# A change to a kernel

A Trainium2 kernel in raw Bass. Each change is traced through the code before it is run; then its result is given, and at the end why.

## The inputs

The reference program's inputs, by name, type and shape:

~~~text
x: float32 [128, 128, 128]
adj: float32 [128, 128, 128]
nodemask: float32 [128, 128]
L0_gnn_W1: float32 [5, 128, 256]
L0_gnn_b1: float32 [5, 256]
L0_gnn_W2: float32 [5, 256, 128]
L0_gnn_b2: float32 [5, 128]
L0_gnn_fusion_w: float32 [5]
L1_gnn_Wq: float32 [128, 128]
L1_gnn_Wk: float32 [128, 128]
L1_gnn_Wv: float32 [128, 128]
L1_gnn_Wo: float32 [128, 128]
L1_gnn_bo: float32 [128]
L2_gnn_W: float32 [128, 128]
L2_gnn_b: float32 [128]
L3_gnn_weight: float32 [5, 128, 128]
L3_gnn_w_ih: float32 [384, 128]
L3_gnn_w_hh: float32 [384, 128]
L3_gnn_b_ih: float32 [384]
L3_gnn_b_hh: float32 [384]
~~~

## The kernel

This version passes the check below. Parts that the changes do not touch are left out, as marked.

~~~python
from contextlib import ExitStack
import concourse.bass as bass
from concourse import mybir
F32 = mybir.dt.float32
ALU = mybir.AluOpType
ACT = mybir.ActivationFunctionType
AX_X = mybir.AxisListType.X
P = 128
GB = 4
NG = 2
W = GB * P
HEADS, DH = 8, 16
NN, NS = 25, 32
GROUPS = [list(range(25)), [0, 1, 2, 3, 4, 5, 6, 7, 8], [0, 9, 10, 11, 12, 13, 14],
          [6, 7, 8, 12, 13, 14], [3, 4, 5, 9, 10, 11]]
NK = len(GROUPS)
LAYERS = 5
LN_EPS, ADJ_EPS = 1e-5, 1e-6
SCALE = float(DH) ** -0.5
PER = dict(
    l0_prep=10 * NG, l0_pow=NG, y_mm=NG, y_t=NG, w1_mm=2 * NG, hid_t=2 * NG, z_mm=2 * NG, z_lo=NG, z_hi=NG,
    o_mm=NG, o_relu=NG, fused=2 * NG, fused_mm=NG, y1=NG,
    ln1=3 * NG, ln1_pow=NG, ln2=3 * NG, ln2_pow=NG, ln3=3 * NG, ln3_pow=NG, x1=NG, x2=NG,
    adjt_mm=NG, adj_t=NG, adj_te=NG, x1t_mm=NG, x1_t=NG, x1_b=NG, k_mm=NG, q_mm=NG, v_mm=NG, k_t=NG, q_t=NG, v_p=NG,
    s_mm=GB * NG, s_max=GB * NG, s_neg=GB * NG, e_act=2 * GB * NG, et_mm=2 * GB * NG, p_t=2 * GB * NG,
    av_mm=GB * NG, o_t=2 * NG, u_mm=2 * NG, den=2 * NG, o_n=2 * NG, ont_mm=2 * NG, on_t=2 * NG, wo_mm=2 * NG, y2=2 * NG,
    deg=3 * NG, deg_pow=NG, dinv=NG, x2t_mm=NG, x2_t=NG, t_mm=NG, t_b=NG, t_d=NG, a_mm=NG, a_relu=NG, y3=NG,
)
PER_GRU = dict(
    a_bin=1, x3=1, x3t_mm=1, h_first=1, h_mm=LAYERS - 1, h_tok=LAYERS - 1,
    agg_mm=LAYERS, agg_t=LAYERS, r_mm=LAYERS, hn_mm=LAYERS, in_mm=LAYERS, zg_mm=LAYERS,
    r_act=LAYERS, u_act=LAYERS, n_act=LAYERS, z_act=LAYERS, rv=LAYERS, rw=LAYERS, hd=LAYERS, he=LAYERS, h_new=LAYERS,
    f_mm=1, y4=1, ln4=3, ln4_pow=1, x4=1,
)
LAG = 3
def attention_steps(half):
    at = (1, half)
    out = [(*at, "x1", 0, 2), (*at, "x1_t", 0, 2), (*at, "qkv", 0, 7)]
    for b in range(GB):
        out += [(*at, "s", b, 4), (*at, "t", b, 3)]
        if b == 2:
            out += [(*at, "on", 0, 2), (*at, "wo", 0, 1)]
        out += [(*at, "a", b, 1)]
        if b == 1:
            out += [(*at, "u", 0, 1)]
    return out + [(*at, "u", 1, 2), (*at, "on", 1, 2), (*at, "wo", 1, 2)]
def first_third_steps(half):
    last, new = (2 - half, 1 - half), (1 - half, 1 - half)
    return [(*new, "l0_prep", 0, 1), (*last, "x2", 0, 3), (*last, "x2_t", 0, 2), (*last, "l2_t", 0, 4), (*last, "l2_agg", 0, 3),
            (*new, "l0_y", 0, 2), (*new, "l0_hid", 0, 3), (*new, "l0_hid", 1, 3), (*new, "l0_z", 0, 2), (*new, "l0_z", 1, 2),
            (*new, "l0_out", 0, 2), (*new, "adj_t", 0, 2), (*new, "l0_add", 0, 3)]
def gated_steps(half):
    this, other = (2, half), (3 - half, 1 - half)
    out = [(*this, "begin", 0, 5)]
    for at, layer in ((this, 0), (other, 3), (this, 1), (other, 4), (this, 2)):
        out += [(*at, kind, layer, t) for kind, t in
                (("turn", 1), ("agg", 2), ("r", 2), ("hn", 1), ("in", 1), ("z", 2))]
    return out + [(*other, "end", 0, 2)]
def body_steps():
    out = []
    for half in range(NG):
        timed = []
        for n, (thread, steps) in enumerate((("A", attention_steps(half)), ("B", first_third_steps(half)), ("R", gated_steps(half)))):
            total, at = sum(s[-1] for s in steps), 0
            for s in steps:
                timed.append((at / total, n, len(timed), thread, s[:-1]))
                at += s[-1]
        out += [(thread, *s) for _, _, _, thread, s in sorted(timed)]
    return out
BODY = body_steps()
SLOTS = [(g, k) for thread, _, g, kind, k in BODY if kind == "agg"]
BEFORE = {slot: SLOTS[n - 1] for n, slot in enumerate(SLOTS)}
LAG_OF = {(g, k): lag for thread, lag, g, kind, k in BODY if kind == "agg"}
SLOT_BEFORE_END = {g: SLOTS[(SLOTS.index((g, LAYERS - 1)) + 1)] for g in range(NG)}
def gnn_stack_kernel(nc, x, adj, nodemask, W1, b1, W2, b2, fusion_w, Wq, Wk, Wv, Wo, bo, L2W, L2b,
                     Wl, w_ih, w_hh, b_ih, b_hh, out):
    NB = x.shape[0]
    ITERS = NB // (GB * NG)
    with ExitStack() as ctx:
        def sb(name, shape, dt=F32):
            return ctx.enter_context(nc.sbuf_tensor(name, shape, dt))
        def sem(name):
            return ctx.enter_context(nc.semaphore(name))
        S = {name: sem(name) for name in PER}
        SG = {name: [sem(f"{name}_g{g}") for g in range(NG)] for name in PER_GRU}
        consts_ready, w_in, w_prep, w_mm, w_evac = (sem(n) for n in ("consts_ready", "w_in", "w_prep", "w_mm", "w_evac"))
        wait_over = sem("wait_over")
        w_exp, w_pool = sem("w_exp"), sem("w_pool")
        x_in = [sem(f"x_in{g}") for g in range(NG)]
# ... lines 90 to 94 left out
        def wait(eng, name, it, k):
            eng.wait_ge(S[name], it * PER[name] + k)
        def wait_g(eng, name, g, it, k):
            eng.wait_ge(SG[name][g], it * PER_GRU[name] + k)
        def passed(eng):
            eng.sem_inc(wait_over, 1)
        def program(eng, steps):
            def iteration(it, some):
                for thread, lag, g, kind, k in BODY:
                    if not some or 0 <= it - lag < ITERS:
                        steps(it - lag, g, kind, k)
            for it in range(LAG):
                iteration(it, True)
            with eng.Fori(LAG, ITERS) as it:
                iteration(it, False)
            for it in range(ITERS, ITERS + LAG):
                iteration(it, True)
        ident = sb("ident", [P, P])
# ... lines 113 to 120 left out
        whn = sb("whn", [P, P])
        comp = sb("comp", [P, LAYERS, 3 * P])
        W1s = sb("W1s", [P, NK, 2 * P])
        W2s = sb("W2s", [P, NK, 2, P])
# ... lines 125 to 164 left out
        x1b = [sb("x1b", [P, GB, P])] * NG
        x2 = [sb("x2", [P, GB, P])] * NG
        y2 = [sb(f"y2_{g}", [P, GB, P]) for g in range(NG)]
        y3 = [sb(f"y3_{g}", [P, GB, P]) for g in range(NG)]
# ... lines 169 to 184 left out
        deg = [sb(f"deg_{g}", [P, GB]) for g in range(NG)]
# ... lines 186 to 188 left out
        dinv = [sb(f"dinv_{g}", [P, GB]) for g in range(NG)]
        t_b = sb("t_b", [P, GB, P])
        t_d = sb("t_d", [P, GB, P])
        a_r = sb("a_r", [P, GB, P])
        x3 = [sb(f"x3_{g}", [P, GB, P]) for g in range(NG)]
        a_bin = [sb(f"a_bin_{g}", [P, GB, P]) for g in range(NG)]
        hT = [sb(f"hT_{g}", [P, W]) for g in range(NG)]
# ... lines 196 to 208 left out
        def bank(name):
            return ctx.enter_context(nc.psum_tensor(name, [P, 512], F32))
        S0, S1, M0, M1, M2, RT, RA, RB = (bank(n) for n in ("S0", "S1", "M0", "M1", "M2", "RT", "RA", "RB"))
        def cols(t):
            return t[:, :, :].rearrange("p b d -> p (b d)")
        def per_graph(v):
            return v.unsqueeze(2).broadcast_to([P, GB, P])
        xr = x.rearrange("b n d -> n b d")
        ar = adj.rearrange("b n m -> n b m")
        outr = out.rearrange("b n d -> n b d")
        WEIGHT_DMAS = 5 + 1 + 1 + 1 + 1 + 1 + 2 + 4 + 2 + 1
        block = ctx.enter_context(nc.Block())
        @block.sync
        def _(sp):
            for i, w in enumerate((Wq, Wk, Wv, Wo, L2W)):
                sp.dma_start(stage[:, i, :], w).then_inc(w_in, 16)
            sp.dma_start(stage[:, WHH:WHH + 3, :], w_hh.rearrange("(c p) d -> p c d", p=P)).then_inc(w_in, 16)
            sp.dma_start(stage[:, WIH:WIH + 3, :], w_ih.rearrange("(c p) d -> p c d", p=P)).then_inc(w_in, 16)
            sp.dma_start(stage[:, WL:WL + LAYERS, :], Wl.rearrange("l c d -> c l d")).then_inc(w_in, 16)
            sp.dma_start(stage[:, MASK, :], nodemask).then_inc(w_in, 16)
            sp.dma_start(W1s[:, :, :], W1.rearrange("g d e -> d g e")).then_inc(w_in, 16)
            for h in range(2):
                sp.dma_start(W2s[:, :, h, :], W2[:, h * P:(h + 1) * P, :].rearrange("g e d -> e g d")).then_inc(w_in, 16)
            sp.wait_ge(w_pool, 1)
            sp.dma_start(stage[0:10, BIAS, :], b1.rearrange("g (h p) -> (g h) p", p=P)).then_inc(w_in, 16)
            sp.dma_start(stage[10:15, BIAS, :], b2).then_inc(w_in, 16)
            sp.dma_start(stage[15:18, BIAS, :], b_ih.rearrange("(c p) -> c p", p=P)).then_inc(w_in, 16)
            sp.dma_start(stage[18:21, BIAS, :], b_hh.rearrange("(c p) -> c p", p=P)).then_inc(w_in, 16)
            sp.dma_start(bo_row[:, :], bo.partition_broadcast(P)).then_inc(w_in, 16)
            sp.dma_start(l2b_row[:, :], L2b.partition_broadcast(P)).then_inc(w_in, 16)
            sp.dma_start(fw[:, :], fusion_w.partition_broadcast(P)).then_inc(w_in, 16)
            def load(g, it, again):
                b0 = it * (NG * GB) + g * GB
                for b in range(GB):
                    if again and b == 0:
                        wait(sp, "y_mm", it - 1, g + 1)
                    sp.dma_start(adjc[g][NS * b:NS * b + NS, :], adj[bass.ds(b0 + b, 1), 0:NS, 0:NS].rearrange("a n d -> (a n) d"))\
                        .then_inc(small_in[g], 16)
                    sp.dma_start(xs[g][NS * b:NS * b + NS, :], x[bass.ds(b0 + b, 1), 0:NS, :].rearrange("a n d -> (a n) d"))\
                        .then_inc(small_in[g], 16)
                if g:
                    wait(sp, "adj_t", it, g)
                    wait(sp, "deg", it, 3 * g)
                elif again:
                    wait(sp, "adj_t", it - 1, NG)
                    wait(sp, "deg", it - 1, 3 * NG)
                sp.dma_start(adjn[g][:, :, :], ar[:, bass.ds(b0, GB), :]).then_inc(adj_in[g], 16)
                if again:
                    wait(sp, "x1", it - 1, g + 1)
                sp.dma_start(xin[g][:, :, :], xr[:, bass.ds(b0, GB), :]).then_inc(x_in[g], 16)
            def load_again(g, it, again):
                b0 = it * (NG * GB) + g * GB
                if again:
                    wait_g(sp, "a_bin", g, it - 1, 1)
                sp.dma_start(adjr[g][:, :, :], ar[:, bass.ds(b0, GB), :]).then_inc(adjr_in[g], 16)
            def spread_keys(g, it):
                wait(sp, "k_t", it, g + 1)
                for h in range(HEADS):
                    r = slice(DH * h, DH * h + DH)
                    sp.dma_start(km[g][r, :, h, :], kT[g][r, :, :]).then_inc(km_in[g], 16)
            def store(g, it):
                b0 = it * (NG * GB) + g * GB
                wait_g(sp, "x4", g, it, 1)
                sp.dma_start(outr[:, bass.ds(b0, GB), :], x4[g][:, :, :]).then_inc(out_done[g], 16)
            ORDER = [(1, 0, "keys"), (0, 0, "load"), (2, 1, "again"), (3, 0, "store"),
                     (1, 1, "keys"), (0, 1, "load"), (1, 0, "again"), (3, 1, "store")]
            def iteration(it, some):
                for lag, g, what in ORDER:
                    if some and not 0 <= it - lag < ITERS:
                        continue
                    n = it - lag
                    again = not (some and n == 0)
                    if what == "keys":
                        spread_keys(g, n)
                    elif what == "load":
                        load(g, n, again)
                    elif what == "again":
                        load_again(g, n, again)
                    else:
                        store(g, n)
            for g in range(NG):
                sp.sem_inc(out_done[g], 16)
            for it in range(LAG):
                iteration(it, True)
            with sp.Fori(LAG, ITERS) as it:
                iteration(it, False)
            for it in range(ITERS, ITERS + LAG + 1):
                iteration(it, True)
            for g in range(NG):
                sp.wait_ge(out_done[g], 16 * (ITERS + 1))
        @block.gpsimd
        def _(pool):
            n = [0]
            def after(ins):
                n[0] += 1
                ins.then_inc(w_pool, 1)
                pool.wait_ge(w_pool, n[0])
# ... lines 306 to 310 left out
            for c, nodes in enumerate(GROUPS):
                a = 0
                while a < len(nodes):
                    b = a
                    while b + 1 < len(nodes) and nodes[b + 1] == nodes[b] + 1:
                        b += 1
                    pool.memset(member[:, c, nodes[a]:nodes[b] + 1], 1.0)
# ... lines 318 to 322 left out
            def root(v, r):
                return pool.tensor_tensor(r[:, :], v[:, :], half_neg[:, 0:GB], ALU.pow)
            def steps(it, g, kind, k):
                if kind == "l0_prep":
                    wait(pool, "l0_prep", it, 10 * g + 5)
                    pool.tensor_tensor(pow0[:, :], deg0_s[:, :], half_neg[:, :], ALU.pow).then_inc(S["l0_pow"], 1)
                elif kind == "l0_add":
                    wait(pool, "ln1", it, 3 * g + 3)
                    root(ve[g][0], rs[g][0]).then_inc(S["ln1_pow"], 1)
                elif kind == "adj_t":
                    wait(pool, "deg", it, 3 * g + 3)
                    root(deg_s[g], deg_p[g]).then_inc(S["deg_pow"], 1)
                elif kind == "x1":
                    wait(pool, "adj_t", it, g + 1)
                    passed(pool)
                    pool.tensor_scalar(cols(adjTe[g]), cols(adjT[g]), 1.0, ADJ_EPS, ALU.mult, ALU.add).then_inc(S["adj_te"], 1)
                elif kind == "x1_t":
                    wait(pool, "x1", it, g + 1)
                    pool.tensor_tensor(x1b[g][:, :, :], x1[g][:, :, :], bo_row[:, :].unsqueeze(1).broadcast_to([P, GB, P]), ALU.add)\
                        .then_inc(S["x1_b"], 1)
                elif kind == "wo" and k == 1:
                    wait(pool, "ln2", it, 3 * g + 3)
                    root(ve[g][1], rs[g][1]).then_inc(S["ln2_pow"], 1)
                elif kind == "l2_t":
                    wait(pool, "t_b", it, g + 1)
                    wait(pool, "dinv", it, g + 1)
                    pool.tensor_tensor(t_d[:, :, :], t_b[:, :, :], per_graph(dinv[g][:, :]), ALU.mult).then_inc(S["t_d"], 1)
                elif kind == "l2_agg":
                    wait(pool, "ln3", it, 3 * g + 3)
                    root(ve[g][2], rs[g][2]).then_inc(S["ln3_pow"], 1)
                elif kind == "z":
                    wait_g(pool, "n_act", g, it, k + 1)
                    pool.tensor_tensor(hd[g][:, :], hT[g][:, :], nn[g][:, :], ALU.subtract).then_inc(SG["hd"][g], 1)
                elif kind == "end":
                    wait_g(pool, "ln4", g, it, 3)
                    root(ve4[g], rs4[g]).then_inc(SG["ln4_pow"][g], 1)
            program(pool, steps)
        @block.scalar
        def _(act):
# ... lines 362 to 364 left out
            def steps(it, g, kind, k):
                n = GB * g + k
                if kind == "l0_y":
                    wait(act, "y_mm", it, g + 1)
                    act.activation(y_t[:, :, :, :].rearrange("p k b n -> p (k b n)"), M2[:, 0:NK * GB * NN], ACT.Copy).then_inc(S["y_t"], 1)
                elif kind == "l0_hid":
                    wait(act, "w1_mm", it, 2 * g + k + 1)
                    for c in range(NK):
# ... lines 373 to 375 left out
                    ins.then_inc(S["hid_t"], 1)
                elif kind == "l0_z" and k == 1:
                    wait(act, "z_mm", it, 2 * g + 2)
                    act.activation(z_s[:, NK - 1, :], M2[:, 0:P], ACT.Copy).then_inc(S["z_hi"], 1)
                elif kind == "l0_out":
                    wait(act, "o_mm", it, g + 1)
                    for c in range(NK):
                        ins = act.activation(o_r[:, c, :, :].rearrange("p b n -> p (b n)"), M2[:, c * GB * NN:(c + 1) * GB * NN],
                                             ACT.Relu, bias=fusion_b2[:, c:c + 1], scale=fusion[:, c:c + 1])
                    ins.then_inc(S["o_relu"], 1)
                elif kind == "adj_t":
                    wait(act, "adjt_mm", it, g + 1)
                    act.activation(cols(adjT[g]), M2[:, :], ACT.Copy).then_inc(S["adj_t"], 1)
                elif kind == "x1_t":
                    wait(act, "x1t_mm", it, g + 1)
# ... lines 391 to 394 left out
                elif kind == "s":
                    wait(act, "s_neg", it, n + 1)
                    for h in range(HEADS):
                        S_ = S0 if h < GB else S1
                        ins = act.activation(e_s[:, h, :], S_[:, (h % GB) * P:(h % GB + 1) * P], ACT.Exp,
                                             bias=s_ng[:, h:h + 1], scale=SCALE)
                        if h % GB == GB - 1:
                            ins.then_inc(S["e_act"], 1)
                elif kind == "a" and k % 2:
                    wait(act, "av_mm", it, n + 1)
                    act.activation(o_ts[:, :, :, :].rearrange("p a h q -> p (a h q)"), M0[:, :], ACT.Copy).then_inc(S["o_t"], 1)
# ... lines 406 to 408 left out
                elif kind == "x2_t":
                    wait(act, "x2t_mm", it, g + 1)
                    act.activation(cols(x2T[g]), M2[:, :], ACT.Copy).then_inc(S["x2_t"], 1)
                elif kind == "begin":
                    wait_g(act, "x3t_mm", g, it, 1)
# ... lines 414 to 430 left out
        def _(dve):
            n = [0]
            def after(ins):
                n[0] += 1
                ins.then_inc(w_prep, 1)
                dve.wait_ge(w_prep, n[0])
# ... lines 437 to 462 left out
            ins.then_inc(w_evac, 1)
            def moments(at, y, st, m, v):
                for b in range(GB):
                    ins = dve.bn_stats(st[:, b, :], y[:, b, :])
                at(ins, 1)
                passed(dve)
                for b in range(GB):
                    ins = dve.bn_aggr(m[:, b, :], st[:, b, :])
                at(ins, 2)
                at(dve.tensor_scalar(v[:, :], m[:, :, 1], LN_EPS, None, ALU.add), 3)
            def front_norm(it, g, j, y):
                name = f"ln{j}"
                def at(ins, k):
                    ins.then_inc(S[name], 1)
                    if k < 3:
                        wait(dve, name, it, 3 * g + k)
                moments(at, y, stats[j - 1], mv[g][j - 1], ve[g][j - 1])
            def last_norm(it, g):
                def at(ins, k):
                    ins.then_inc(SG["ln4"][g], 1)
                    if k < 3:
                        wait_g(dve, "ln4", g, it, k)
                moments(at, y4[g], stats4[g], mv4[g], ve4[g])
            def normalise(o, y, m, r):
                for b in range(GB):
                    ins = dve.tensor_scalar(o[:, b, :], y[:, b, :], m[:, b, 0:1], r[:, b:b + 1], ALU.subtract, ALU.mult)
                return ins
            def steps(it, g, kind, k):
                n = GB * g + k
                if kind == "l0_prep":
                    done = [10 * g]
                    def then(ins):
                        done[0] += 1
                        ins.then_inc(S["l0_prep"], 1)
                        wait(dve, "l0_prep", it, done[0])
                    dve.wait_ge(small_in[g], (it + 1) * (16 * 2 * GB))
                    then(dve.tensor_tensor(a_i[:, :], adjc[g][:, :], ident_small[:, :], ALU.add))
# ... lines 500 to 513 left out
                    then(ins)
                elif kind == "l0_z" and k == 0:
                    wait(dve, "z_mm", it, 2 * g + 1)
                    dve.tensor_copy(z_s[:, 0:GB, :].rearrange("p k d -> p (k d)"), M2[:, :]).then_inc(S["z_lo"], 1)
                elif kind == "l0_out":
                    wait(dve, "o_relu", it, g + 1)
                    dve.tensor_tensor(o_m[:, :, :, :], o_r[:, :, :, :],
                                      member[:, :, 0:NN].unsqueeze(2).broadcast_to([P, NK, GB, NN]), ALU.mult).then_inc(S["fused"], 1)
                    wait(dve, "fused", it, 2 * g + 1)
                    dve.tensor_reduce(f_t[:, :], o_m[:, :, :, :].rearrange("p k b n -> p (b n) k"), AX_X, ALU.add)\
                        .then_inc(S["fused"], 1)
                elif kind == "l0_add":
                    dve.wait_ge(x_in[g], (it + 1) * 16)
                    wait(dve, "fused_mm", it, g + 1)
                    dve.tensor_tensor(xin[g][0:NN, :, :].rearrange("p b d -> p (b d)"), M2[0:NN, :],
                                      xin[g][0:NN, :, :].rearrange("p b d -> p (b d)"), ALU.add).then_inc(S["y1"], 1)
                    wait(dve, "y1", it, g + 1)
                    front_norm(it, g, 1, xin[g])
                elif kind == "adj_t":
                    dve.wait_ge(adj_in[g], (it + 1) * 16)
                    dve.tensor_reduce(deg[g][:, :], adjn[g][:, :, :], AX_X, ALU.add).then_inc(S["deg"], 1)
                    wait(dve, "deg", it, 3 * g + 1)
                    dve.tensor_scalar(deg_z[g][:, :], deg[g][:, :], 0.0, None, ALU.is_equal).then_inc(S["deg"], 1)
                    wait(dve, "deg", it, 3 * g + 2)
                    dve.tensor_tensor(deg_s[g][:, :], deg[g][:, :], deg_z[g][:, :], ALU.add).then_inc(S["deg"], 1)
                elif kind == "x1":
                    wait(dve, "ln1_pow", it, g + 1)
                    normalise(x1[g], xin[g], mv[g][0], rs[g][0]).then_inc(S["x1"], 1)
                elif kind == "x2":
                    wait(dve, "ln2_pow", it, g + 1)
                    normalise(x2[g], y2[g], mv[g][1], rs[g][1]).then_inc(S["x2"], 1)
                    wait(dve, "deg_pow", it, g + 1)
                    dve.scalar_tensor_tensor(dinv[g][:, :], deg[g][:, :], 0.0, deg_p[g][:, :], ALU.not_equal, ALU.mult)\
# ... lines 547 to 573 left out
                elif kind == "wo":
# ... lines 575 to 578 left out
                    if k == 1:
                        wait(dve, "y2", it, 2 * g + 2)
                        front_norm(it, g, 2, y2[g])
                elif kind == "l2_t":
                    wait(dve, "t_mm", it, g + 1)
                    dve.tensor_tensor(t_b[:, :, :], M2[:, :].rearrange("p (b d) -> p b d", b=GB),
                                      l2b_row[:, :].unsqueeze(1).broadcast_to([P, GB, P]), ALU.add).then_inc(S["t_b"], 1)
                elif kind == "l2_agg":
                    wait(dve, "a_mm", it, g + 1)
                    wait(dve, "x2", it, g + 1)
                    dve.scalar_tensor_tensor(a_r[:, :, :], M2[:, :].rearrange("p (b d) -> p b d", b=GB), 0.0,
                                             per_graph(dinv[g][:, :]), ALU.max, ALU.mult).then_inc(S["a_relu"], 1)
                    wait(dve, "a_relu", it, g + 1)
                    dve.tensor_tensor(cols(y3[g]), cols(a_r), cols(x2[g]), ALU.add).then_inc(S["y3"], 1)
                    wait(dve, "y3", it, g + 1)
                    front_norm(it, g, 3, y3[g])
                elif kind == "begin":
                    dve.wait_ge(adjr_in[g], (it + 1) * 16)
                    dve.tensor_scalar(cols(a_bin[g]), cols(adjr[g]), 0.0, None, ALU.not_equal).then_inc(SG["a_bin"][g], 1)
                    wait(dve, "ln3_pow", it, g + 1)
                    normalise(x3[g], y3[g], mv[g][2], rs[g][2]).then_inc(SG["x3"][g], 1)
                elif kind == "agg":
                    wait_g(dve, "agg_mm", g, it, k + 1)
                    dve.tensor_copy(agg[g][:, :], RT[:, :]).then_inc(SG["agg_t"][g], 1)
                elif kind == "hn":
                    wait_g(dve, "r_act", g, it, k + 1)
                    wait_g(dve, "u_act", g, it, k + 1)
                    dve.scalar_tensor_tensor(un[g][:, :], tr[g][:, :], 1.0, un[g][:, :], ALU.add, ALU.mult).then_inc(SG["rv"][g], 1)
                elif kind == "in":
                    wait_g(dve, "rv", g, it, k + 1)
                    wait_g(dve, "in_mm", g, it, k + 1)
                    dve.tensor_tensor(tr[g][:, :], RA[:, :], un[g][:, :], ALU.add).then_inc(SG["rw"][g], 1)
                elif kind == "z":
                    wait_g(dve, "hd", g, it, k + 1)
                    wait_g(dve, "z_act", g, it, k + 1)
                    dve.scalar_tensor_tensor(hd[g][:, :], tz[g][:, :], 1.0, hd[g][:, :], ALU.add, ALU.mult).then_inc(SG["he"][g], 1)
                    wait_g(dve, "he", g, it, k + 1)
                    dve.scalar_tensor_tensor(hT[g][:, :], hd[g][:, :], 0.5, nn[g][:, :], ALU.mult, ALU.add).then_inc(SG["h_new"][g], 1)
                elif kind == "end":
                    wait_g(dve, "f_mm", g, it, 1)
                    for b in range(GB):
                        in_graph = wT[:, MASK, bass.ds(it * (NG * GB) + g * GB + b, 1)]
                        ins = dve.scalar_tensor_tensor(y4[g][:, b, :], RT[:, b * P:(b + 1) * P], in_graph,
                                                       x3[g][:, b, :], ALU.mult, ALU.add)
                    ins.then_inc(SG["y4"][g], 1)
                    wait_g(dve, "y4", g, it, 1)
# ... lines 625 to 630 left out
        def _(pe):
            def turn(o, i, rows=P):
                return pe.transpose(o, i, ident[0:rows, 0:rows])
            pe.wait_ge(consts_ready, 1)
            pe.wait_ge(w_in, 16 * WEIGHT_DMAS)
            banks = [S0, S1, M0, M1, RT]
            for i in range(18):
                ins = turn(banks[i // 4][:, (i % 4) * P:(i % 4 + 1) * P], stage[:, i, :])
                if i % 4 == 3 or i == 17:
                    ins.then_inc(w_mm, 1)
            pe.wait_ge(w_evac, 5)
            for i in range(LAYERS):
                pe.matmul([RA, RB, M2, S0, S1][i][:, 0:3 * P], wT[:, WL + i, :], wT[:, WIH:WIH + 3, :].rearrange("p c f -> p (c f)"),
                          start=True, stop=True).then_inc(w_mm, 1)
            pe.wait_ge(w_evac, 7)
            def gate(o, l, c, w, g, last):
                if c is not None:
                    ins = pe.matmul(o[:, :], comp[:, l, c * P:(c + 1) * P], agg[g][:, :], start=True, stop=w is None)
                if w is not None:
                    ins = pe.matmul(o[:, :], w, hT[g][:, :], start=c is None, stop=True)
                ins.then_inc(SG[last][g], 1)
            def slot_before(name, it, g, k):
                g2, k2 = BEFORE[g, k]
                back = LAG_OF[g2, k2] - LAG_OF[g, k] + (SLOTS.index((g, k)) == 0)
                if not (isinstance(it, int) and not 0 <= it - back < ITERS):
                    wait_g(pe, name, g2, it - back, k2 + 1)
            def steps(it, g, kind, k):
                n = GB * g + k
                if kind == "l0_y":
                    wait(pe, "l0_prep", it, 10 * g + 10)
                    pe.wait_ge(small_in[g], (it + 1) * (16 * 2 * GB))
                    if not (isinstance(it, int) and it == 0):
                        wait(pe, "a_relu", it - 1, g + 1)
                    elif g:
                        wait(pe, "y1", it, g)
                    pe.matmul(M2[:, 0:NK * GB * NN], xs[g][:, :], nat[:, :, :, :].rearrange("p k b n -> p (k b n)"),
                              start=True, stop=True).then_inc(S["y_mm"], 1)
                elif kind == "l0_hid":
                    if k == 0:
                        wait(pe, "y_t", it, g + 1)
                    else:
                        wait(pe, "hid_t", it, 2 * g + 1)
                    for c in range(NK):
                        ins = pe.matmul(M2[:, c * GB * NN:(c + 1) * GB * NN], W1s[:, c, k * P:(k + 1) * P],
                                        y_t[:, c, :, :].rearrange("p b n -> p (b n)"), start=True, stop=True)
                    ins.then_inc(S["w1_mm"], 1)
                elif kind == "l0_z":
                    if k == 0:
                        wait(pe, "hid_t", it, 2 * g + 2)
                    else:
                        wait(pe, "z_lo", it, g + 1)
                    for c in (range(GB) if k == 0 else [NK - 1]):
                        for h in range(2):
                            ins = pe.matmul(M2[:, (c % GB) * P:(c % GB + 1) * P], hid_t[:, h, c, :, :].rearrange("p b n -> p (b n)"),
                                            W2s[:, c, h, :], start=(h == 0), stop=(h == 1))
                    ins.then_inc(S["z_mm"], 1)
                elif kind == "l0_out":
                    wait(pe, "z_hi", it, g + 1)
                    for c in range(NK):
                        ins = pe.matmul(M2[:, c * GB * NN:(c + 1) * GB * NN], z_s[:, c, :],
                                        nat[:, c, :, :].rearrange("p b n -> p (b n)"), start=True, stop=True)
                    ins.then_inc(S["o_mm"], 1)
                elif kind == "adj_t":
                    pe.wait_ge(adj_in[g], (it + 1) * 16)
                    wait(pe, "o_relu", it, g + 1)
                    for q in range(GB):
                        ins = turn(M2[:, q * P:(q + 1) * P], adjn[g][:, q, :])
                    ins.then_inc(S["adjt_mm"], 1)
                elif kind == "l0_add":
                    wait(pe, "fused", it, 2 * g + 2)
                    wait(pe, "adj_t", it, g + 1)
                    for q in range(GB):
                        ins = pe.matmul(M2[0:NN, q * P:(q + 1) * P], f_t[:, q * NN:(q + 1) * NN], ident[:, :], start=True, stop=True)
                    ins.then_inc(S["fused_mm"], 1)
                elif kind == "x1_t":
                    wait(pe, "x1", it, g + 1)
                    for q in range(GB):
                        ins = turn(M0[:, q * P:(q + 1) * P], x1[g][:, q, :])
                    ins.then_inc(S["x1t_mm"], 1)
                elif kind == "qkv":
# ... lines 711 to 716 left out
                elif kind == "s":
                    if k == 0:
                        wait(pe, "k_t", it, g + 1)
                        wait(pe, "q_t", it, g + 1)
                        pe.wait_ge(km_in[g], (it + 1) * (16 * HEADS))
                    else:
                        wait(pe, "p_t", it, 2 * n)
                    for j, S_ in enumerate((S0, S1)):
# ... lines 725 to 733 left out
                elif kind == "a":
# ... lines 735 to 738 left out
                    for h in range(HEADS):
                        wait(pe, "p_t", it, 2 * n + h // GB + 1) if h % GB == 0 else None
                        c = (k % 2) * 2 * P + (h // GB) * P
                        r = NS * (h % GB)
                        ins = pe.matmul(M0[r:r + NS, c:c + P], vp[g][:, k, h, :], p_s[:, h, :], start=True, stop=True)
                    ins.then_inc(S["av_mm"], 1)
                elif kind == "u":
                    wait(pe, "o_t", it, 2 * g + k + 1)
                    if k == 0:
                        wait(pe, "v_p", it, g + 1)
                    else:
                        wait(pe, "y2", it, 2 * g + 1)
                    for j in range(4):
                        ins = turn(M1[:, j * P:(j + 1) * P], o_ts[:, j // 2, j % 2, :])
                    ins.then_inc(S["u_mm"], 1)
                elif kind == "on":
                    wait(pe, "o_n", it, 2 * g + k + 1)
                    for j in range(2):
                        ins = turn(M0[:, j * P:(j + 1) * P], o_ns[:, j, :, :].rearrange("p h d -> p (h d)"))
                    ins.then_inc(S["ont_mm"], 1)
                elif kind == "wo":
                    wait(pe, "on_t", it, 2 * g + k + 1)
                    for j in range(2):
                        ins = pe.matmul(M1[:, j * P:(j + 1) * P], on_ts[:, j, :], wT[:, WO, :], start=True, stop=True)
                    ins.then_inc(S["wo_mm"], 1)
                elif kind == "x2_t":
                    wait(pe, "x2", it, g + 1)
                    for q in range(GB):
                        ins = turn(M2[:, q * P:(q + 1) * P], x2[g][:, q, :])
                    ins.then_inc(S["x2t_mm"], 1)
                elif kind == "l2_t":
                    wait(pe, "x2_t", it, g + 1)
                    for q in range(GB):
                        ins = pe.matmul(M2[:, q * P:(q + 1) * P], x2T[g][:, q, :], wT[:, WL2, :], start=True, stop=True)
                    ins.then_inc(S["t_mm"], 1)
                elif kind == "l2_agg":
                    wait(pe, "t_d", it, g + 1)
                    for q in range(GB):
                        ins = pe.matmul(M2[:, q * P:(q + 1) * P], adjT[g][:, q, :], t_d[:, q, :], start=True, stop=True)
                    ins.then_inc(S["a_mm"], 1)
                elif kind == "begin":
                    wait_g(pe, "x3", g, it, 1)
                    for q in range(GB):
                        ins = turn(RT[:, q * P:(q + 1) * P], x3[g][:, q, :])
                    ins.then_inc(SG["x3t_mm"][g], 1)
                elif kind == "turn" and k:
                    wait_g(pe, "h_new", g, it, k)
                    slot_before("agg_t", it, g, k)
                    if k == LAYERS - 2 and not (isinstance(it, int) and it + g == 0):
                        wait_g(pe, "y4", 1 - g, it + g - 1, 1)
                    for q in range(GB):
                        ins = turn(RT[:, q * P:(q + 1) * P], hT[g][:, q * P:(q + 1) * P])
                    ins.then_inc(SG["h_mm"][g], 1)
                elif kind == "agg":
                    if k == 0:
                        wait_g(pe, "a_bin", g, it, 1)
                        wait_g(pe, "h_first", g, it, 1)
                    else:
                        wait_g(pe, "h_tok", g, it, k)
                    src = x3[g] if k == 0 else h_tok[g]
                    for q in range(GB):
                        ins = pe.matmul(RT[:, q * P:(q + 1) * P], src[:, q, :], a_bin[g][:, q, :], start=True, stop=True)
                    ins.then_inc(SG["agg_mm"][g], 1)
                elif kind == "r":
                    wait_g(pe, "agg_t", g, it, k + 1)
                    slot_before("rw", it, g, k)
                    gate(RA, k, 0, wT[:, WHH, :], g, "r_mm")
                elif kind == "hn":
                    slot_before("z_act", it, g, k)
                    gate(RB, k, None, whn[:, :], g, "hn_mm")
                elif kind == "in":
                    wait_g(pe, "r_act", g, it, k + 1)
                    gate(RA, k, 2, None, g, "in_mm")
                elif kind == "z":
                    wait_g(pe, "u_act", g, it, k + 1)
                    gate(RB, k, 1, wT[:, WHH + 1, :], g, "zg_mm")
                elif kind == "end":
                    wait_g(pe, "h_new", g, it, LAYERS)
                    g2, k2 = SLOT_BEFORE_END[g]
                    back = LAG_OF[g2, k2] - LAG_OF[g, LAYERS - 1]
                    if not (isinstance(it, int) and not 0 <= it - back < ITERS):
                        wait_g(pe, "agg_t", g2, it - back, k2 + 1)
                    for q in range(GB):
                        ins = turn(RT[:, q * P:(q + 1) * P], hT[g][:, q * P:(q + 1) * P])
                    ins.then_inc(SG["f_mm"][g], 1)
            program(pe, steps)
_INS = ['x', 'adj', 'nodemask', 'L0_gnn_W1', 'L0_gnn_b1', 'L0_gnn_W2', 'L0_gnn_b2', 'L0_gnn_fusion_w', 'L1_gnn_Wq',
        'L1_gnn_Wk', 'L1_gnn_Wv', 'L1_gnn_Wo', 'L1_gnn_bo', 'L2_gnn_W', 'L2_gnn_b', 'L3_gnn_weight', 'L3_gnn_w_ih',
        'L3_gnn_w_hh', 'L3_gnn_b_ih', 'L3_gnn_b_hh']
def kernel(**inputs):
    import numpy as _np
    import concourse.bacc as _bacc
    from concourse import mybir as _mybir
    from concourse.bass_utils import run_bass_kernel_spmd as _run
    nc = _bacc.Bacc("TRN2", target_bir_lowering=False, num_devices=1)
    arrays, args = {}, []
    for name in _INS:
        a = _np.ascontiguousarray(inputs[name])
        arrays[f"in_{name}_dram"] = a
        args.append(nc.dram_tensor(f"in_{name}_dram", a.shape, _mybir.dt.from_np(a.dtype), kind="ExternalInput").ap())
    args.append(nc.dram_tensor("out_0_dram", inputs["x"].shape, _mybir.dt.float32, kind="ExternalOutput").ap())
    gnn_stack_kernel(nc, *args)
    r = _run(nc, [arrays], core_ids=[0])
    return r.results[0]["out_0_dram"]
~~~

## The check

Each version is built for the chip and then run in the instruction-level simulator with its race detector on. The run must end, and the outputs must be finite and agree with the reference within bounds. A version can fail by a data race, a semaphore race, a deadlock, NaN or inf, wrong values, a read of memory that it has not written, or a refusal by the build. The simulator fills memory that was never written with NaN and refuses most reads of bytes that still belong to an earlier tile. The race detector takes semaphore waits and drains, with what follows from them, as order. Queue order serves between TensorE's matmuls and transposes, except in the row-tile case below; on another engine it does not order a compute instruction's write after an earlier compute instruction's read, whatever the distance. It also counts as data races, when nothing orders them, two engines on one PSUM bank and 32-partition quadrant, reads included; two matmuls from different row tiles of one tiling mode into one bank and quadrant; and two Pool instructions in which different Q7 cores both read or both write the same 16 partitions, the cores being counted from each operand's start partition. A wait on an engine's compute instruction covers its earlier compute instructions. Most reads of SBUF or PSUM bytes last written under another tensor's name are refused, padding included.

## Change 1, to the kernel above

~~~diff
--- before.py
+++ after.py
@@ -45,17 +45,20 @@
             out += [(*at, "u", 0, 1)]
     return out + [(*at, "u", 1, 2), (*at, "on", 1, 2), (*at, "wo", 1, 2)]
 def first_third_steps(half):
-    last, new = (2 - half, 1 - half), (1 - half, 1 - half)
-    return [(*new, "l0_prep", 0, 1), (*last, "x2", 0, 3), (*last, "x2_t", 0, 2), (*last, "l2_t", 0, 4), (*last, "l2_agg", 0, 3),
-            (*new, "l0_y", 0, 2), (*new, "l0_hid", 0, 3), (*new, "l0_hid", 1, 3), (*new, "l0_z", 0, 2), (*new, "l0_z", 1, 2),
-            (*new, "l0_out", 0, 2), (*new, "adj_t", 0, 2), (*new, "l0_add", 0, 3)]
+    end, last, start = (1 - half, 1 - half), (2 - half, 1 - half), (0, half)
+    return [(*end, "l0_z", 0, 2), (*end, "l0_z", 1, 2), (*end, "l0_out", 0, 2),
+            (*last, "x2", 0, 1), (*last, "x2_t", 0, 2), (*last, "l2_t", 0, 4), (*last, "l2_agg", 0, 3),
+            (*end, "adj_t", 0, 2), (*end, "l0_add", 0, 3),
+            (*start, "l0_prep", 0, 4), (*start, "l0_y", 0, 2), (*start, "l0_hid", 0, 3), (*start, "l0_hid", 1, 3)]
 def gated_steps(half):
-    this, other = (2, half), (3 - half, 1 - half)
-    out = [(*this, "begin", 0, 5)]
+    this, other, new = (2, half), (3 - half, 1 - half), (2 - half, 1 - half)
+    out = []
     for at, layer in ((this, 0), (other, 3), (this, 1), (other, 4), (this, 2)):
+        if at == this and layer == 2:
+            out += [(*other, "end", 0, 1), (*new, "bin", 0, 0)]
         out += [(*at, kind, layer, t) for kind, t in
                 (("turn", 1), ("agg", 2), ("r", 2), ("hn", 1), ("in", 1), ("z", 2))]
-    return out + [(*other, "end", 0, 2)]
+    return out[:-1] + [(*new, "x3", 0, 0), out[-1], (*new, "begin", 0, 1)]
 def body_steps():
     out = []
     for half in range(NG):
@@ -71,7 +74,6 @@
 SLOTS = [(g, k) for thread, _, g, kind, k in BODY if kind == "agg"]
 BEFORE = {slot: SLOTS[n - 1] for n, slot in enumerate(SLOTS)}
 LAG_OF = {(g, k): lag for thread, lag, g, kind, k in BODY if kind == "agg"}
-SLOT_BEFORE_END = {g: SLOTS[(SLOTS.index((g, LAYERS - 1)) + 1)] for g in range(NG)}
 def gnn_stack_kernel(nc, x, adj, nodemask, W1, b1, W2, b2, fusion_w, Wq, Wk, Wv, Wo, bo, L2W, L2b,
                      Wl, w_ih, w_hh, b_ih, b_hh, out):
     NB = x.shape[0]
@@ -237,7 +239,7 @@
             sp.dma_start(bo_row[:, :], bo.partition_broadcast(P)).then_inc(w_in, 16)
             sp.dma_start(l2b_row[:, :], L2b.partition_broadcast(P)).then_inc(w_in, 16)
             sp.dma_start(fw[:, :], fusion_w.partition_broadcast(P)).then_inc(w_in, 16)
-            def load(g, it, again):
+            def load_small(g, it, again):
                 b0 = it * (NG * GB) + g * GB
                 for b in range(GB):
                     if again and b == 0:
@@ -246,6 +248,8 @@
                         .then_inc(small_in[g], 16)
                     sp.dma_start(xs[g][NS * b:NS * b + NS, :], x[bass.ds(b0 + b, 1), 0:NS, :].rearrange("a n d -> (a n) d"))\
                         .then_inc(small_in[g], 16)
+            def load(g, it, again):
+                b0 = it * (NG * GB) + g * GB
                 if g:
                     wait(sp, "adj_t", it, g)
                     wait(sp, "deg", it, 3 * g)
@@ -270,8 +274,8 @@
                 b0 = it * (NG * GB) + g * GB
                 wait_g(sp, "x4", g, it, 1)
                 sp.dma_start(outr[:, bass.ds(b0, GB), :], x4[g][:, :, :]).then_inc(out_done[g], 16)
-            ORDER = [(1, 0, "keys"), (0, 0, "load"), (2, 1, "again"), (3, 0, "store"),
-                     (1, 1, "keys"), (0, 1, "load"), (1, 0, "again"), (3, 1, "store")]
+            ORDER = [(0, 0, "small"), (1, 0, "keys"), (3, 0, "store"), (2, 1, "again"), (0, 0, "load"),
+                     (0, 1, "small"), (1, 1, "keys"), (3, 1, "store"), (1, 0, "again"), (0, 1, "load")]
             def iteration(it, some):
                 for lag, g, what in ORDER:
                     if some and not 0 <= it - lag < ITERS:
@@ -280,6 +284,8 @@
                     again = not (some and n == 0)
                     if what == "keys":
                         spread_keys(g, n)
+                    elif what == "small":
+                        load_small(g, n, again)
                     elif what == "load":
                         load(g, n, again)
                     elif what == "again":
@@ -592,9 +598,10 @@
                     dve.tensor_tensor(cols(y3[g]), cols(a_r), cols(x2[g]), ALU.add).then_inc(S["y3"], 1)
                     wait(dve, "y3", it, g + 1)
                     front_norm(it, g, 3, y3[g])
-                elif kind == "begin":
+                elif kind == "bin":
                     dve.wait_ge(adjr_in[g], (it + 1) * 16)
                     dve.tensor_scalar(cols(a_bin[g]), cols(adjr[g]), 0.0, None, ALU.not_equal).then_inc(SG["a_bin"][g], 1)
+                elif kind == "x3":
                     wait(dve, "ln3_pow", it, g + 1)
                     normalise(x3[g], y3[g], mv[g][2], rs[g][2]).then_inc(SG["x3"][g], 1)
                 elif kind == "agg":
@@ -659,10 +666,8 @@
                 if kind == "l0_y":
                     wait(pe, "l0_prep", it, 10 * g + 10)
                     pe.wait_ge(small_in[g], (it + 1) * (16 * 2 * GB))
-                    if not (isinstance(it, int) and it == 0):
-                        wait(pe, "a_relu", it - 1, g + 1)
-                    elif g:
-                        wait(pe, "y1", it, g)
+                    if not (isinstance(it, int) and it + g == 0):
+                        wait(pe, "y1", it + g - 1, 2 - g)
                     pe.matmul(M2[:, 0:NK * GB * NN], xs[g][:, :], nat[:, :, :, :].rearrange("p k b n -> p (k b n)"),
                               start=True, stop=True).then_inc(S["y_mm"], 1)
                 elif kind == "l0_hid":
@@ -692,7 +697,10 @@
                     ins.then_inc(S["o_mm"], 1)
                 elif kind == "adj_t":
                     pe.wait_ge(adj_in[g], (it + 1) * 16)
-                    wait(pe, "o_relu", it, g + 1)
+                    if isinstance(it, int) and it == 0:
+                        wait(pe, "o_relu", it, g + 1)
+                    else:
+                        wait(pe, "a_relu", it - 1, g + 1)
                     for q in range(GB):
                         ins = turn(M2[:, q * P:(q + 1) * P], adjn[g][:, q, :])
                     ins.then_inc(S["adjt_mm"], 1)
@@ -763,6 +771,8 @@
                     ins.then_inc(S["wo_mm"], 1)
                 elif kind == "x2_t":
                     wait(pe, "x2", it, g + 1)
+                    if not (isinstance(it, int) and it + 1 == ITERS):
+                        wait(pe, "o_relu", it + 1, g + 1)
                     for q in range(GB):
                         ins = turn(M2[:, q * P:(q + 1) * P], x2[g][:, q, :])
                     ins.then_inc(S["x2t_mm"], 1)
@@ -778,13 +788,15 @@
                     ins.then_inc(S["a_mm"], 1)
                 elif kind == "begin":
                     wait_g(pe, "x3", g, it, 1)
+                    if not (isinstance(it, int) and it + g == 0):
+                        wait_g(pe, "agg_t", 1 - g, it + g - 1, 3)
                     for q in range(GB):
                         ins = turn(RT[:, q * P:(q + 1) * P], x3[g][:, q, :])
                     ins.then_inc(SG["x3t_mm"][g], 1)
                 elif kind == "turn" and k:
                     wait_g(pe, "h_new", g, it, k)
                     slot_before("agg_t", it, g, k)
-                    if k == LAYERS - 2 and not (isinstance(it, int) and it + g == 0):
+                    if k == 2 and not (isinstance(it, int) and it + g == 0):
                         wait_g(pe, "y4", 1 - g, it + g - 1, 1)
                     for q in range(GB):
                         ins = turn(RT[:, q * P:(q + 1) * P], hT[g][:, q * P:(q + 1) * P])
@@ -814,10 +826,6 @@
                     gate(RB, k, 1, wT[:, WHH + 1, :], g, "zg_mm")
                 elif kind == "end":
                     wait_g(pe, "h_new", g, it, LAYERS)
-                    g2, k2 = SLOT_BEFORE_END[g]
-                    back = LAG_OF[g2, k2] - LAG_OF[g, LAYERS - 1]
-                    if not (isinstance(it, int) and not 0 <= it - back < ITERS):
-                        wait_g(pe, "agg_t", g2, it - back, k2 + 1)
                     for q in range(GB):
                         ins = turn(RT[:, q * P:(q + 1) * P], hT[g][:, q * P:(q + 1) * P])
                     ins.then_inc(SG["f_mm"][g], 1)
~~~

### Trace

1. Hunks in order.
 - `first_third_steps`: thread B becomes `l0_z`, `l0_out` of `end`; `x2`..`l2_agg` of `last`; `adj_t`, `l0_add` of `end`; `l0_prep`..`l0_hid` of `start`. Bank M2 and `nat`, `hid_t`, `z_s`, `x2`, `adjT`.
 - `gated_steps`: `end` moves before layer 2 of `this`; `begin` splits into `bin`, `x3`, `begin`, now for the group that starts next. Bank RT, `a_bin`, `x3`, `hT`.
 - `SLOT_BEFORE_END` removed.
 - SP: `load` splits into `load_small` and `load`; new `ORDER`.
 - DVE: kind `begin` becomes `bin` and `x3`.
 - PE waits: `l0_y` waits for `y1`; `adj_t` for `a_relu` of the previous trip; `x2_t` for `o_relu` of `it + 1`; `begin` for `agg_t`; `turn` takes the `y4` wait at k 2; `end` loses its `agg_t` wait.

2. Order at loop index i. B, half 0: z/out g1(i-1); x2..agg g1(i-2); adj_t/add g1(i-1); prep..hid g0(i). Half 1: z/out g0(i); x2..agg g0(i-1); adj_t/add g0(i); prep..hid g1(i). Every shared S counter sees g0(n), g1(n), g0(n+1), so `it * PER + k` still names the right event. Dynamic trips run i = 3..ITERS-1, with integers outside.

3. Does each M2 write follow the previous evacuation?
 - z k=0 g1(i-1) waits `hid_t` 2g+2, the evacuation of the last hid; z k=1 waits `z_lo`; out waits `z_hi`.
 - `x2_t` g1(i-2) waits `o_relu`(i-1, 2), value 2(i-1)+2, produced just before on ACT.
 - `l2_t` waits `x2_t`. `l2_agg` waits `t_d`, and Pool waited for `t_b`.
 - `adj_t` g1(i-1) waits `a_relu`(i-2, 2). `l0_add` waits `adj_t`. `l0_y` g0(i) waits `y1`(i-1, 2); for g1(i) it waits `y1`(i, 1), which is g0(i).
 The chain is closed for middle trips.

4. M2 at the ends. For it = 0, `adj_t` waits `o_relu`(0, g+1); no `l2_agg` ran between. `l0_y` g0(0) skips its wait, but `l0_prep` comes from DVE after its setup. For it = ITERS-1, `x2_t` skips `o_relu`. For g0 the last M2 reader is `y1` of g1(ITERS-1); for g1 it is `a_relu` of g0(ITERS-1). Both are earlier DVE instructions than the `x2` that `wait(pe, "x2", it, g + 1)` names, and a wait covers earlier ones. In dynamic trips it+1 is at most i, below ITERS, so the awaited event exists.

5. Can single buffers of layer 0 be overwritten while pending across halves? `nat` is written by prep g and read by `l0_y` g and, a half later, `l0_out` g. The next prep is the other group's, after that `l0_out`, and DVE has waited `o_relu` by then. `hid_t` is read by z before the next hid, whose ACT write waits `w1_mm` behind those PE reads. `y_t` is the same with `y_mm`. The rest of the prep body is left out, but it is a whole step as before and its printed `then` waits after each instruction.

6. Removal of the `a_relu` wait at `l0_y`: who needed it? `adjT[g]` is overwritten by ACT `adj_t` for it, and read by PE `l2_agg` and Pool `adj_te` for it-1. PE `adj_t` now waits `a_relu`(it-1, g+1), and ACT waits `adjt_mm`. `deg[g]` is reduced anew after `dinv` of it-1: Pool `t_d` waited `dinv`, PE waited `t_d`, DVE waited `a_mm`, so even the same-engine write after read is ordered. `deg_p` follows through `deg`.

7. R order. Half 0: g0(i-2) L0; g1(i-3) L3; g0 L1; g1 L4; end g1(i-3); bin g1(i-2); g0 L2 up to `in`; x3 g1(i-2); z; begin g1(i-2). Half 1: g1(i-2) L0; g0(i-2) L3; g1 L1; g0 L4; end g0(i-2); bin g0(i-1); g1 L2 with x3 g0(i-1); begin g0(i-1), used by half 0 of i+1. The zero-time steps keep list position through the `len(timed)` sort key. `SLOTS` and `LAG_OF` values are unchanged.

8. RT. End g1(i-3) follows `agg` g1 L4; its `h_new` 5 is written by DVE after `agg_t` 5, so the deleted wait is not needed there. Turn k=2 g0(i-2) waits `y4`(g1, i-3); for g1(i-2) it waits `y4`(g0, i-2). Both name the end just before. Begin g1(i-2) waits `agg_t`(g0, i-2, 3), and begin g0(i-1) waits `agg_t`(g1, i-2, 3): layer 2 of the slot just before. Then `agg` k=0 waits `h_first`; the ACT lines under `begin` are partly left out, but that is the handover used before. Turn k=3 waits `slot_before` on L0.

9. RT at the ends. Begin g0(0), at i=1 half 1, has nothing before it. Turn k=2 g0(0) skips `y4`, and no end has run. At i=ITERS+2, g1(ITERS-1) L3 has its own `h_new` 3 behind all RT reads; its end follows its own L4.

10. Buffers of R. `x3[g1]` is rewritten for i-2 after `y4` of i-3 read it, and DVE waits `y4` in `end`. PE's layer-0 reads of x3 were evacuated long before. `a_bin[g1]` is rewritten after DVE waited `agg_mm` for L4, its last reader. `hT[g1]` is rewritten by ACT after `x3t_mm`, behind `f_mm` and `h_new` 5, with Pool's `hd` read behind `he`. Does x3 find its input? `l2_agg` of g1(i-2) starts at 13/33 of half 0, and x3 sits at 44/47; `ln3_pow` is Pool's in that step.

11. SP deadlock? At i:
 - small g0 waits y_mm(i-1); keys g0 waits `k_t` early in half 0; store g0(i-3) was normalised at i-1.
 - again g1(i-2) waits `a_bin` g1(i-3), from i-1, and feeds bin g1(i-2).
 - load g0 waits `adj_t`/`deg` of g1(i-1), half 0 of i, whose input came at i-1, and `x1` g0(i-1).
 - small g1 and keys g1 serve half 1. Store g1(i-3) ends in half 0. Again g0(i-1) waits `a_bin` g0(i-2) and feeds bin g0(i-1). Load g1 waits g0(i) `adj_t`, half 1, for use at i+1.
 Nothing awaited depends on a later SP item. All compute waits added point backwards in BODY, so no cycle appears among the engines.

12. Input reuse: `adjc`/`xs` stay protected by `y_mm`, which follows both readers; `adjn` by `adj_t` and `deg`; `xin[g]` by `x1`; `adjr[g]` by its own `a_bin`. The DMA completion semaphores are still waited at full totals, as the Trainium skill's DMA page requires when it says only the full count means landed data. The `x4` reuse lines are left out; store g0(i-3) is issued before end g0(i-2) could need it, and store g1(i-4) at i-1.

13. Thread A is untouched: x1 g0(i-1) follows l0_add from i-1 half 1, and x1 g1(i-1) follows l0_add from i half 0. `mv`/`rs` of slot 0 are rewritten only after x1 used them.

14. Weighing: no fault found. The riskiest new access is PE's `x2_t` write to M2 between two layer-0 phases, closed by `wait(pe, "o_relu", it + 1, g + 1)`; next is `begin` into RT, closed by `agg_t` at 3. Residual doubt lies in left-out lines. The version is expected to pass.

Verdict before the run: it passes the check (chance of passing: 86 in 100).

### Result

The version passed the check.

## Why change 1 passed

A near version failed with a data race:

~~~text
RaceCondition: Single-core race (core 0)
READ(deg_p_0) without proper synchronization with prior op WRITE(deg_p_0) which is Pool instruction #37, but this READ is only synchronized with Pool instructions through #35.
Prior Instruction I-448 :  PL TensorTensor wait:S[deg]>=9 out=[dt.float32@deg_p_0_set:[[4, 128], [1, 4]]] in=[dt.float32@deg_s_0_set:[[4, 128], [1, 4]], dt.float32@half_neg_set:[[5, 128], [1, 4]]] op=AluOpType.pow  update:S[deg_pow]++1
[cut]
~~~

From that version to this one:

~~~diff
--- before.py
+++ after.py
@@ -47,6 +47,7 @@
 def first_third_steps(half):
     end, last, start = (1 - half, 1 - half), (2 - half, 1 - half), (0, half)
-    return [(*end, "l0_z", 0, 2), (*end, "l0_z", 1, 2), (*end, "l0_out", 0, 2), (*end, "adj_t", 0, 2), (*end, "l0_add", 0, 3),
+    return [(*end, "l0_z", 0, 2), (*end, "l0_z", 1, 2), (*end, "l0_out", 0, 2),
             (*last, "x2", 0, 1), (*last, "x2_t", 0, 2), (*last, "l2_t", 0, 4), (*last, "l2_agg", 0, 3),
+            (*end, "adj_t", 0, 2), (*end, "l0_add", 0, 3),
             (*start, "l0_prep", 0, 4), (*start, "l0_y", 0, 2), (*start, "l0_hid", 0, 3), (*start, "l0_hid", 1, 3)]
 def gated_steps(half):
@@ -666,9 +667,5 @@
                     wait(pe, "l0_prep", it, 10 * g + 10)
                     pe.wait_ge(small_in[g], (it + 1) * (16 * 2 * GB))
-                    if g == 0 and not (isinstance(it, int) and it < 2):
-                        wait(pe, "a_relu", it - 2, NG)
-                    elif g == 1 and not (isinstance(it, int) and it < 1):
-                        wait(pe, "a_relu", it - 1, 1)
-                    elif g or it:
+                    if not (isinstance(it, int) and it + g == 0):
                         wait(pe, "y1", it + g - 1, 2 - g)
                     pe.matmul(M2[:, 0:NK * GB * NN], xs[g][:, :], nat[:, :, :, :].rearrange("p k b n -> p (k b n)"),
@@ -701,5 +698,8 @@
                 elif kind == "adj_t":
                     pe.wait_ge(adj_in[g], (it + 1) * 16)
-                    wait(pe, "o_relu", it, g + 1)
+                    if isinstance(it, int) and it == 0:
+                        wait(pe, "o_relu", it, g + 1)
+                    else:
+                        wait(pe, "a_relu", it - 1, g + 1)
                     for q in range(GB):
                         ins = turn(M2[:, q * P:(q + 1) * P], adjn[g][:, q, :])
@@ -772,4 +772,6 @@
                 elif kind == "x2_t":
                     wait(pe, "x2", it, g + 1)
+                    if not (isinstance(it, int) and it + 1 == ITERS):
+                        wait(pe, "o_relu", it + 1, g + 1)
                     for q in range(GB):
                         ins = turn(M2[:, q * P:(q + 1) * P], x2[g][:, q, :])
~~~

`deg`, `deg_p` and `adjT` have one copy per group, so trip n's `adj_t` step must stay behind trip n-1's `x2` to `l2_agg` steps. The list puts `(*last, "x2", 0, 1)` through `"l2_agg"` before `(*end, "adj_t", 0, 2)`, and both name the same group, 1 - half, one trip apart.

DVE therefore reads `deg_p[g]` into `dinv[g]` for trip n-1 before it issues the three `deg` instructions of trip n. Pool's root waits `wait(pool, "deg", it, 3 * g + 3)`. By the check's rule, a wait on an instruction covers that engine's earlier ones, so the old read precedes the new write.

The near version placed `adj_t` first. Its message names a Pool write of `deg_p_0` with `S[deg]>=9`. That is 1 * 6 + 3, group 0 of trip 1. The cut message does not name the reader, likely the `dinv` instruction of trip 0. It waits only `deg_pow` 1, whereas trip 1's root for group 0 brings that counter to 3. The overwrite can thus come before the read, and in that issue order a wait on the newer root would order it but read trip 1's value.

`adjT` is held by PE's `wait(pe, "a_relu", it - 1, g + 1)` ahead of ACT's overwrite. Chip behaviour was not run.

The trace in hindsight. Step 6 decided it: it followed `deg` past `dinv` and added "`deg_p` follows through `deg`", the very buffer in the near message. It gave the chain through `t_d` and `a_mm`, and step 2 supplied the list order. It left the Pool reader `adj_te` unclosed; the `t_d` wait covers it, as a later Pool instruction.

Step 14 ranked the M2 write of `x2_t` as riskiest, while the near run broke at `deg_p`. Steps 5, 8, 10 and 12 lean partly on left-out lines (the prep body, the ACT side of `begin`, the `x4` reuse). The pass settles those in the simulator only.

To carry over. When a pipeline step of a newer trip is moved relative to an older trip's steps of the same group, check every single-copy-per-group buffer, small ones such as `deg_p` included: where a compute instruction makes the old read, it must be an earlier compute instruction, on the same engine, than the one whose wait releases the new write, or be ordered by its own wait, a chain of waits or an explicit drain.
